# A change to a kernel

A Trainium2 kernel in Tile. Each change is traced through the code before it is run; then its result is given, and at the end why.

## The inputs

The reference program's inputs, by name, type and shape:

~~~text
x: float32 [4, 512, 128, 64]
L0_conv_ln_attn_g: float32 [8192]
L0_conv_ln_attn_b: float32 [8192]
L0_conv_ln_freq_g: float32 [8192]
L0_conv_ln_freq_b: float32 [8192]
L0_conv_ln_time_g: float32 [8192]
L0_conv_ln_time_b: float32 [8192]
L0_conv_Wk: float32 [8192, 64]
L0_conv_Wv: float32 [8192, 64]
L0_conv_Wr: float32 [8192, 64]
L0_conv_Wo: float32 [64, 8192]
L0_conv_w_decay: float32 [64]
L0_conv_freq_W: float32 [64, 64, 3]
L0_conv_freq_b: float32 [64]
L0_conv_time_W: float32 [8192, 1, 3]
L0_conv_time_b: float32 [8192]
L0_conv_time_ln_g: float32 [8192]
L0_conv_time_ln_b: float32 [8192]
L0_conv_ffn_W1: float32 [64, 256]
L0_conv_ffn_b1: float32 [256]
L0_conv_ffn_W2: float32 [256, 64]
L0_conv_ffn_b2: float32 [64]
L1_conv_w_real: float32 [64, 128, 128]
L1_conv_w_imag: float32 [64, 128, 128]
~~~

## The kernel

This version passes the check below.

~~~python
from contextlib import ExitStack
import numpy as np
import concourse.bass as bass
import concourse.tile as tile
from concourse import mybir
from concourse.masks import make_identity
from concourse._compat import with_exitstack
F32 = mybir.dt.float32
AF = mybir.ActivationFunctionType
ALU = mybir.AluOpType
PSUM = bass.MemoryType.PSUM
DRAM = bass.MemoryType.DRAM
P = 128
T = 512
NF = 128
H = 64
D = NF * H
NCH = D // P
SL = 512
NS = D // SL
NPR = NCH // 2
NT = T // P
S = 64
FF = 4 * H
M = 128
KMA = 25
HALO = KMA // 2
MODES = np.concatenate([np.arange(0, M, 2), np.arange(1, M, 2)])
EPS = 1e-5
G1, B1, G2, B2, G3, B3, TB, G4, B4, W0, W1, W2 = range(12)
@with_exitstack
def conv_seq_kernel(
    ctx: ExitStack,
    tc: tile.TileContext,
    x: bass.AP,
    xt: bass.AP,
    vecs: bass.AP,
    wkvr: bass.AP,
    wo: bass.AP,
    wdec: bass.AP,
    wconv: bass.AP,
    fbias: bass.AP,
    w1: bass.AP,
    fb1: bass.AP,
    w2: bass.AP,
    fb2: bass.AP,
    wri: bass.AP,
    dft: bass.AP,
    dfte: bass.AP,
    idft: bass.AP,
    avg: bass.AP,
    avgh: bass.AP,
    out: bass.AP,
):
    B = x.shape[0]
    dram = ctx.enter_context(tc.tile_pool(name="dram", bufs=1, space=DRAM))
    x4 = [dram.tile([T, D], F32, tag=f"x4_{b}", name=f"x4_{b}") for b in range(B)]
    layer0(tc, dram, x, xt, vecs, wkvr, wo, wdec, wconv, fbias, w1, fb1, w2, fb2, x4)
    layer1(tc, x4, wri, dft, dfte, idft, avg, avgh, out)
@with_exitstack
def layer0(ctx, tc, dram, x, xt, vecs, wkvr, wo, wdec, wconv, fbias, w1, fb1, w2, fb2, x4):
    nc = tc.nc
    B = x.shape[0]
    x2d = [dram.tile([NCH, P, T], F32, tag=f"x2_{b}", name=f"x2_{b}") for b in range(B)]
    tod = [dram.tile([NCH, P, T], F32, tag=f"to_{b}", name=f"to_{b}") for b in range(B)]
    cgd = dram.tile([NCH, P], F32, tag="cgd", name="cgd")
    const = ctx.enter_context(tc.tile_pool(name="const", bufs=1))
    fr = ctx.enter_context(tc.tile_pool(name="fr", bufs=3))
    bk = ctx.enter_context(tc.tile_pool(name="bk", bufs=2))
    rowp = ctx.enter_context(tc.tile_pool(name="rowp", bufs=1))
    tiny = ctx.enter_context(tc.tile_pool(name="tiny", bufs=2))
    ps_a = ctx.enter_context(tc.tile_pool(name="ps_a", bufs=1, space=PSUM))
    ps_c = ctx.enter_context(tc.tile_pool(name="ps_c", bufs=1, space=PSUM))
    ps_s = ctx.enter_context(tc.tile_pool(name="ps_s", bufs=1, space=PSUM))
    ps_m = ctx.enter_context(tc.tile_pool(name="ps_m", bufs=1, space=PSUM))
    ps_p = ctx.enter_context(tc.tile_pool(name="ps_p", bufs=1, space=PSUM))
    def two(pool, tag):
        return pool.tile([P, 2, SL], F32, tag=tag, name=tag)
    ident = const.tile([P, P], F32, name="ident")
    make_identity(nc, ident)
    mhalf = const.tile([P, NT], F32, name="mhalf")
    nc.gpsimd.memset(mhalf, -0.5)
    ones = const.tile([P, 32], F32, name="ones")
    nc.gpsimd.memset(ones, 1.0)
    pick = const.tile([P, 2], F32, name="pick")
    nc.gpsimd.memset(pick, 0.0)
    for q in range(4):
        nc.gpsimd.memset(pick[32 * q : 32 * q + 1, q % 2 : q % 2 + 1], 1.0 / D)
    onesd = const.tile([P, 1], F32, name="onesd")
    nc.gpsimd.memset(onesd, 1.0 / D)
    def load(name, src):
        t = const.tile(list(src.shape), F32, name=name)
        nc.scalar.dma_start(t, src)
        return t
    vec = load("vec", vecs)
    wc_sb = load("wc_sb", wconv)
    dec = load("dec", wdec)
    fb_sb = load("fb_sb", fbias)
    w1_sb = load("w1_sb", w1)
    fb1_sb = load("fb1_sb", fb1)
    w2_sb = load("w2_sb", w2)
    fb2_sb = load("fb2_sb", fb2)
    sel = const.tile([P, 2, 2, S], F32, name="sel")
    for k in range(2):
        for i in range(2):
            nc.vector.tensor_copy(sel[:, k, i, :], ident[:, k * S : (k + 1) * S])
    nc.scalar.activation(dec, dec, AF.Exp)
    nc.scalar.activation(dec, dec, AF.Exp, scale=-1.0)
    decb = const.tile([P, T], F32, name="decb")
    nc.vector.tensor_copy(decb, dec.to_broadcast([P, T]))
    cb = const.tile([P, NCH], F32, name="cb")
    cgr = const.tile([P, NCH // 4, P], F32, name="cgr")
    tb_all = const.tile([P, NCH], F32, name="tb_all")
    fix = const.tile([P, NCH, 2], F32, name="fix")
    def prepare():
        cg = tiny.tile([P, NCH], F32, tag="t0", name="cg", bufs=1)
        pc = two(ps_c, "c")
        for k, v in ((0, B2), (1, G2)):
            o = pc[:, k, :]
            nc.tensor.matmul(o[:, 0:NCH], lhsT=wc_sb[:, 0:P], rhs=vec[:, v, :], start=True, stop=True)
            nc.tensor.matmul(
                o[0:H, 1:NCH], lhsT=wc_sb[H:P, P:], rhs=vec[H:P, v, 0 : NCH - 1], start=False, stop=True,
                skip_group_check=True,
            )
            nc.tensor.matmul(
                o[H:P, 0 : NCH - 1], lhsT=wc_sb[0:H, P:], rhs=vec[0:H, v, 1:NCH], start=False, stop=True,
                skip_group_check=True,
            )
        nc.vector.tensor_scalar(cb, pc[:, 0, 0:NCH], fb_sb, None, ALU.add)
        nc.vector.tensor_scalar_mul(cg, pc[:, 1, 0:NCH], -1.0)
        pg = two(ps_c, "c")
        nc.tensor.transpose(pg[0:NCH, 0, 0:P], cg, ident)
        cgt = tiny.tile([NCH, P], F32, tag="cgt", name="cgt", bufs=1)
        nc.vector.tensor_copy(cgt, pg[0:NCH, 0, 0:P])
        nc.scalar.dma_start(cgd, cgt)
        cg4 = cgd.rearrange("(i q) p -> q i p", q=4)
        for q in range(4):
            nc.scalar.dma_start(cgr[32 * q : 32 * q + 1, :, :], cg4[q : q + 1])
        t0 = tiny.tile([P, NCH], F32, tag="t0", name="t0", bufs=1)
        t1 = tiny.tile([P, NCH], F32, tag="t1", name="t1", bufs=1)
        nc.vector.tensor_tensor(t0, vec[:, W0, :], vec[:, B3, :], ALU.mult)
        nc.vector.tensor_tensor(t1, vec[:, W1, :], vec[:, B3, :], ALU.mult)
        nc.vector.tensor_tensor(t1, t1, t0, ALU.add)
        nc.vector.tensor_scalar_mul(fix[:, :, 0], t1, -1.0)
        nc.vector.tensor_scalar_mul(fix[:, :, 1], t0, -1.0)
        nc.vector.tensor_tensor(tb_all, vec[:, W2, :], vec[:, B3, :], ALU.mult)
        nc.vector.tensor_tensor(tb_all, tb_all, t1, ALU.add)
        nc.vector.tensor_tensor(tb_all, tb_all, vec[:, TB, :], ALU.add)
        for k in (W0, W1, W2):
            nc.vector.tensor_tensor(vec[:, k, :], vec[:, k, :], vec[:, G3, :], ALU.mult)
    sums = {}
    def rsqrt(rs, var):
        nc.gpsimd.tensor_scalar(rs, var, EPS, None, ALU.add)
        nc.gpsimd.tensor_tensor(rs, rs, mhalf, ALU.pow)
    def cols(name):
        return tiny.tile([P, NT], F32, tag=name, name=name)
    def spread(ps, col):
        for t in range(NT):
            nc.tensor.matmul(
                ps[:, t * P : (t + 1) * P], lhsT=col[:, t : t + 1].to_broadcast([P, P]), rhs=ident,
                start=True, stop=True,
            )
    def add_up(st, i, pair, squares, first, last):
        for j in range(2):
            for k, src in ((0, pair), (1, squares)):
                q = 2 * j + k
                nc.tensor.matmul(
                    st[32 * q : 32 * q + 32, :], lhsT=ones, rhs=src[:, j, :],
                    start=first, stop=last,
                )
    def finish(st, ps, tag):
        s_sb = rowp.tile([P, SL], F32, tag="s", name="s_sb")
        nc.scalar.copy(s_sb, st)
        pm = ps()
        for t in range(NT):
            nc.tensor.matmul(
                pm[:, 0, 2 * t : 2 * t + 2], lhsT=s_sb[:, t * P : (t + 1) * P], rhs=pick,
                start=True, stop=True,
            )
        me = tiny.tile([P, NT, 2], F32, tag=f"me{tag}", name="me")
        nc.vector.tensor_copy(me.rearrange("p t k -> p (t k)"), pm[:, 0, 0 : 2 * NT])
        return me[:, :, 0], me[:, :, 1]
    def moments(mean, square, tag):
        var, rs, mrs = cols(f"var{tag}"), cols(f"rs{tag}"), cols(f"mrs{tag}")
        nc.vector.tensor_tensor(var, mean, mean, ALU.mult)
        nc.vector.tensor_tensor(var, square, var, ALU.subtract)
        rsqrt(rs, var)
        nc.vector.tensor_tensor(mrs, mean, rs, ALU.mult)
        return rs, mrs
    def rows(ps, a, b, names):
        pb = ps()
        spread(pb[:, 0, :], a)
        spread(pb[:, 1, :], b)
        both = rowp.tile([P, 2, SL], F32, tag=names, name=names)
        nc.scalar.copy(both, pb)
        return both[:, 0, :], both[:, 1, :]
    def pair_of(row):
        return row.unsqueeze(1).to_broadcast([P, 2, SL])
    def load_x(b, i):
        xp = fr.tile([P, 2, SL], F32, tag="xp", name="xp")
        nc.sync.dma_start(xp, xt[b, 2 * i : 2 * i + 2].rearrange("c p t -> p c t"))
        return xp
    def c_bank():
        return two(ps_c, "c")
    attention = {}
    carried = {}
    causal = {}
    free_s = [True]
    def project(b):
        pa = two(ps_m, "m") if b == 1 else two(ps_a, "a")
        if b == 0:
            psum_w = two(ps_m, "m")
            psum_q = ps_p.tile([P, SL], F32, tag="p", name="psum_q")
            st = ps_s.tile([P, SL], F32, tag="s", name="st")
        else:
            stt = rowp.tile([P, NT, NS, 6], F32, tag="stt", name="stt")
        waiting = None
        for i in range(NPR):
            first, last = i == 0, i == NPR - 1
            wq = fr.tile([P, 2, 4 * S + 1], F32, tag="wq", name="wq")
            nc.sync.dma_start(wq[:, :, 0 : 4 * S], wkvr[2 * i : 2 * i + 2].rearrange("c p s -> p c s"))
            xp = load_x(b, i)
            if b == 0:
                nc.gpsimd.memset(wq[:, :, 4 * S :], 1.0)
                for j in range(2):
                    c = 2 * i + j
                    at = dict(start=c == 0, stop=c == NCH - 1)
                    w = wq[:, j, :]
                    nc.tensor.matmul(psum_w[:, 0, 0:2], lhsT=w[:, 0:P], rhs=vec[:, G1 : B1 + 1, c], **at)
                    nc.tensor.matmul(psum_w[0:S, 1, 0:2], lhsT=w[:, P : P + S], rhs=vec[:, G1 : B1 + 1, c], **at)
                    nc.tensor.matmul(psum_q[S:P, 0 : S + 1], lhsT=w[:, P + S : P + 2 * S], rhs=w[:, P + S :], **at)
                sq1 = bk.tile([P, 2, SL], F32, tag="sq", name="sq1", bufs=3)
                nc.scalar.activation(sq1, xp, AF.Square)
                if waiting is not None:
                    add_up(st, *waiting, i == 1, False)
                waiting = i, xp, sq1
            else:
                s, h = i // 2, i % 2 * 2
                xk = fr.tile([P, 2, SL], F32, tag="xk", name="xk", bufs=2)
                nc.sync.dma_start(
                    xk, x[b, h * P : (h + 2) * P, s * SL : (s + 1) * SL].rearrange("(t p) d -> p t d", p=P)
                )
                for t in range(2):
                    nc.vector.bn_stats(stt[:, h + t, s, :], xk[:, t, :])
            for j in range(2):
                w = wq[:, j, 0 : 3 * S]
                nc.vector.tensor_scalar_mul(w, w, vec[:, G1, 2 * i + j : 2 * i + j + 1])
            for j in range(2):
                for k in range(2):
                    nc.tensor.matmul(
                        pa[:, k, :], lhsT=wq[:, j, k * P : (k + 1) * P], rhs=xp[:, j, :],
                        start=first and j == 0, stop=last and j == 1,
                    )
                yield 1.0
        if b == 0:
            add_up(st, *waiting, False, True)
        kvrg = rowp.tile([P, 2, SL], F32, tag="kvrg", name="kvrg")
        nc.scalar.copy(kvrg, pa)
        if b == 0:
            attention[b] = kvrg, st, psum_w, psum_q
        else:
            attention[b] = kvrg, stt
    def attend_and_convolve(b):
        kvrg, *left = attention.pop(b)
        rs, sq = cols("rs1"), cols("sq1")
        mean = cols("mean1")
        var = cols("var1")
        if b == 0:
            st, psum_w, psum_q = left
            m1, s1 = finish(st, c_bank, 1)
            nc.vector.tensor_copy(mean, m1)
            nc.vector.tensor_copy(sq, s1)
            nc.vector.tensor_tensor(var, mean, mean, ALU.mult)
            nc.vector.tensor_tensor(var, sq, var, ALU.subtract)
        else:
            stt, = left
            mv = tiny.tile([P, NT, 2], F32, tag="mv", name="mv")
            for t in range(NT):
                nc.vector.bn_aggr(mv[:, t, :], stt[:, t, :, :])
            nc.vector.tensor_copy(mean, mv[:, :, 0])
            nc.vector.tensor_tensor(sq, mean, mean, ALU.mult)
            nc.vector.tensor_tensor(sq, sq, mv[:, :, 1], ALU.add)
            nc.vector.tensor_copy(var, mv[:, :, 1])
        rsqrt(rs, var)
        if b == 0:
            w_sb = const.tile([P, 2, 2], F32, name="w_sb")
            nc.vector.tensor_copy(w_sb[:, 0, :], psum_w[:, 0, 0:2])
            nc.vector.tensor_copy(w_sb[0:S, 1, :], psum_w[0:S, 1, 0:2])
            pw = two(ps_c, "c")
            for q, (k, n) in enumerate(((0, P), (1, P), (0, S))):
                nc.tensor.matmul(
                    pw[:, 0, 2 * q : 2 * q + 2], lhsT=sel[0:n, k, :, :].rearrange("p i s -> p (i s)"),
                    rhs=w_sb[0:n, q // 2, :], start=True, stop=True,
                )
            gw = sums["gw"] = const.tile([P, 3], F32, name="gw")
            bw = sums["bw"] = const.tile([P, 3], F32, name="bw")
            pw3 = pw[:, 0, 0:6].rearrange("p (q k) -> p q k", k=2)
            nc.vector.tensor_scalar_mul(gw, pw3[:, :, 0], -1.0)
            nc.vector.tensor_copy(bw, pw3[:, :, 1])
            qo = sums["qo"] = const.tile([P, S + 1], F32, name="qo")
            nc.vector.tensor_copy(qo[S:P, 0:S], psum_q[S:P, 0:S])
            nc.vector.tensor_scalar_mul(qo[S:P, S:], psum_q[S:P, S : S + 1], 1.0 / D)
        gw, bw, qo = sums["gw"], sums["bw"], sums["qo"]
        rb, mb = rows(c_bank, rs, mean, "rm")
        yield CHAIN
        pk = two(ps_a, "a")
        for k in range(2):
            nc.tensor.matmul(
                pk[:, k, :], lhsT=sel[:, k, :, :].rearrange("p i s -> p (i s)"), rhs=kvrg[:, 0, :],
                start=True, stop=True,
            )
        kv = fr.tile([P, 2, SL], F32, tag="x1", name="kv")
        for k in range(2):
            nc.vector.scalar_tensor_tensor(kv[:, k, :], mb, gw[:, k : k + 1], pk[:, k, :], ALU.mult, ALU.add)
            nc.vector.tensor_tensor(kv[:, k, :], kv[:, k, :], rb, ALU.mult)
        pr = two(ps_a, "a")
        nc.tensor.matmul(
            pr[:, 0, :], lhsT=sel[0:S, 0, :, :].rearrange("p i s -> p (i s)"), rhs=kvrg[0:S, 1, :],
            start=True, stop=True,
        )
        nc.vector.tensor_scalar(kv[:, 1, :], kv[:, 1, :], bw[:, 1:2], None, ALU.add)
        nc.vector.scalar_tensor_tensor(kv[:, 0, :], kv[:, 0, :], bw[:, 0:1], kv[:, 1, :], ALU.add, ALU.mult)
        yield CHAIN
        state = rowp.tile([P, SL], F32, tag="state", name="state")
        nc.vector.tensor_tensor_scan(state, decb, kv[:, 0, :], 0.0, ALU.mult, ALU.add)
        rg = rowp.tile([P, SL], F32, tag="rg", name="rg")
        nc.vector.scalar_tensor_tensor(rg, mb, gw[:, 2:3], pr[:, 0, :], ALU.mult, ALU.add)
        nc.vector.tensor_tensor(rg, rg, rb, ALU.mult)
        nc.scalar.activation(rg, rg, AF.Sigmoid, bias=bw[:, 2:3])
        rst = rowp.tile([P, SL], F32, tag="rst", name="rst")
        nc.vector.tensor_tensor(rst, rg, state, ALU.mult)
        yield CHAIN
        pq = two(ps_c, "c")
        nc.tensor.matmul(pq[S:P, 0, :], lhsT=qo[S:P, 0:S], rhs=rst[S:P, :], start=True, stop=True)
        hs = rowp.tile([P, SL], F32, tag="rg", name="hs")
        nc.vector.scalar_tensor_tensor(hs[S:P, :], kvrg[S:P, 1, :], 2.0, pq[S:P, 0, :], ALU.mult, ALU.add)
        nc.vector.tensor_tensor(hs[S:P, :], hs[S:P, :], rst[S:P, :], ALU.mult)
        pe = two(ps_a, "a")
        for t in range(NT):
            tt = slice(t * P, (t + 1) * P)
            nc.tensor.matmul(pe[:, 0, t : t + 1], lhsT=rst[S:P, tt], rhs=qo[S:P, S:], start=True, stop=True)
            nc.tensor.matmul(pe[:, 1, t : t + 1], lhsT=hs[S:P, tt], rhs=onesd[S:P, :], start=True, stop=True)
        mean2 = cols("mean2")
        nc.vector.tensor_tensor(mean2, pe[:, 0, 0:NT], mean, ALU.add)
        nc.vector.tensor_tensor(sq, pe[:, 1, 0:NT], sq, ALU.add)
        rs, mrs = moments(mean2, sq, 2)
        rb, mb = rows(c_bank, rs, mrs, "rm")
        yield CHAIN
        st = ps_s.tile([P, SL], F32, tag="s", name="st")
        free_s[0] = False
        x1s, zs, waiting = {}, {}, {}
        def attend(i):
            xp = load_x(b, i)
            wo_sb = fr.tile([P, P], F32, tag="wo", name="wo_sb")
            nc.sync.dma_start(wo_sb, wo[:, i, :])
            at = two(ps_a, "a")
            for j in range(2):
                js = slice(j * S, (j + 1) * S)
                nc.tensor.matmul(at[:, j, :], lhsT=wo_sb[js, :], rhs=rst[js, :], start=True, stop=True)
            x1 = x1s[i] = fr.tile([P, 2, SL], F32, tag="x1", name="x1")
            nc.vector.tensor_tensor(x1, at, xp, ALU.add)
            z = zs[i] = fr.tile([P, 2, SL], F32, tag="z", name="z", bufs=4)
            for j in range(2):
                c = 2 * i + j
                nc.vector.scalar_tensor_tensor(z[:, j, :], x1[:, j, :], vec[:, G2, c : c + 1], rb, ALU.mult, ALU.mult)
        def convolve(i):
            z = zs[i]
            cv = two(ps_m, "m") if b > 0 and i % 2 else c_bank()
            for j in range(2):
                q = (2 * i + j) % 4 * 32
                nc.tensor.matmul(
                    cv[:, j, :], lhsT=cgr[q : q + 1, i // 2, :], rhs=mb[q : q + 1, :], start=True, stop=False
                )
            for j in range(2):
                if 2 * i + j > 0:
                    prev = z[:, 0, :] if j else zs[i - 1][:, 1, :]
                    nc.tensor.matmul(cv[0:H, j, :], lhsT=wc_sb[H:P, P:], rhs=prev[H:P, :], start=False,
                                     stop=False)
                if 2 * i + j < NCH - 1:
                    after = zs[i + 1][:, 0, :] if j else z[:, 1, :]
                    nc.tensor.matmul(cv[H:P, j, :], lhsT=wc_sb[0:H, P:], rhs=after[0:H, :], start=False,
                                     stop=False)
            for j in range(2):
                nc.tensor.matmul(cv[:, j, :], lhsT=wc_sb[:, 0:P], rhs=z[:, j, :], start=False, stop=True)
            for j in range(2):
                c = 2 * i + j
                nc.scalar.activation(cv[:, j, :], cv[:, j, :], AF.Gelu_apprx_tanh, bias=cb[:, c : c + 1])
            x2 = two(bk, "x2")
            nc.vector.tensor_tensor(x2, cv, x1s.pop(i), ALU.add)
            nc.gpsimd.dma_start(x2d[b][2 * i : 2 * i + 2].rearrange("c p t -> p c t"), x2)
            sq2 = bk.tile([P, 2, SL], F32, tag="sq", name="sq2", bufs=3)
            nc.scalar.activation(sq2, x2, AF.Square)
            zs.pop(i - 1, None)
            waiting[i] = x2, sq2
        for i in range(NPR + 3):
            if i > 2:
                add_up(st, i - 3, *waiting.pop(i - 3), i == 3, i == NPR + 2)
            if 1 < i < NPR + 2:
                convolve(i - 2)
                yield 5.0
            if i < NPR:
                attend(i)
            yield 2.0
        mean3, sq3 = finish(st, lambda: two(ps_a, "a"), 3)
        free_s[0] = True
        carried[b] = rows(c_bank, *moments(mean3, sq3, 3), "rm3")
    def fetch(tag, src, b, i):
        t = bk.tile([P, 2, SL + 2], F32, tag=tag, name=tag, bufs=3 if tag == "kx" else 2)[:, :, 0:SL]
        nc.sync.dma_start(t, src[b][2 * i : 2 * i + 2].rearrange("c p t -> p c t"))
        return t
    def convolve_time(b):
        rb, mb = carried.pop(b)
        st = two(ps_a, "a")[:, 0, :] if b == B - 1 else ps_p.tile([P, SL], F32, tag="p", name="st4")
        waiting = {}
        for i in range(NPR + 2):
            if i > 1:
                add_up(st, i - 2, *waiting.pop(i - 2), i == 2, i == NPR + 1)
            if i < NPR:
                x2 = fetch("kx", x2d, b, i)
                xr = two(bk, "kd")
                nc.vector.tensor_tensor(xr, x2, pair_of(rb), ALU.mult)
                xh = bk.tile([P, 2, SL + 2], F32, tag="kh", name="xh")
                nc.gpsimd.memset(xh[:, :, 0:2], 0.0)
                nc.vector.tensor_tensor(xh[:, :, 2:], xr, pair_of(mb), ALU.subtract)
                to = bk.tile([P, 2, SL], F32, tag="k3", name="to", bufs=3)
                for j in range(2):
                    c = slice(2 * i + j, 2 * i + j + 1)
                    nc.scalar.activation(
                        to[:, j, :], xh[:, j, 2:], AF.Identity, bias=tb_all[:, c], scale=vec[:, W2, c]
                    )
                    for k, w in ((1, W1), (0, W0)):
                        nc.vector.scalar_tensor_tensor(
                            to[:, j, :], xh[:, j, k : SL + k], vec[:, w, c], to[:, j, :], ALU.mult, ALU.add
                        )
                cc = slice(2 * i, 2 * i + 2)
                nc.vector.tensor_tensor(to[:, :, 0:2], to[:, :, 0:2], fix[:, cc, :], ALU.add)
                nc.gpsimd.dma_start(tod[b][cc].rearrange("c p t -> p c t"), to)
                sq = bk.tile([P, 2, SL], F32, tag="sq4", name="sq4", bufs=2)
                nc.scalar.activation(sq, to, AF.Square)
                waiting[i] = to, sq
            yield 1.0
        mean, sq = finish(st, c_bank, 4)
        rs, mrs = moments(mean, sq, 4)
        causal[b] = rows(c_bank, rs, mrs, "rm" if b == B - 1 else "rm4")
    def feed_forward(b):
        rb, mb = causal.pop(b)
        def residual(i):
            x2 = fetch("kx", x2d, b, i)
            to = fetch("kh", tod, b, i)
            d = two(bk, "kd")
            nc.vector.tensor_tensor(d, to, pair_of(rb), ALU.mult)
            nc.vector.tensor_tensor(d, d, pair_of(mb), ALU.subtract)
            x3 = bk.tile([P, 2, SL], F32, tag="k3", name="x3", bufs=3)
            for j in range(2):
                c = slice(2 * i + j, 2 * i + j + 1)
                nc.scalar.activation(d[:, j, :], d[:, j, :], AF.Identity, bias=vec[:, B4, c], scale=vec[:, G4, c])
            nc.vector.tensor_tensor(x3, d, x2, ALU.add)
            return x3
        x3s = {0: residual(0)}
        mids, x4s, obs = {}, {}, {}
        def widen(c, m):
            x3 = x3s[c // 2][:, c % 2, :]
            pm = c_bank() if m else two(ps_m, "m")
            for h in range(2):
                hs = slice(h * H, (h + 1) * H)
                nc.tensor.matmul(
                    pm[:, h, :], lhsT=w1_sb[hs, m * P : (m + 1) * P], rhs=x3[hs, :], start=True, stop=True
                )
            mid = mids[c, m] = bk.tile([P, 2, SL], F32, tag="mid", name="mid", bufs=4)
            nc.scalar.activation(mid, pm, AF.Gelu_apprx_tanh, bias=fb1_sb[:, m : m + 1])
        def narrow(c):
            pa = ps_p.tile([P, SL], F32, tag="p", name="pa")
            for m in range(2):
                mid = mids.pop((c, m))
                for h in range(2):
                    nc.tensor.matmul(
                        pa[h * H : (h + 1) * H, :], lhsT=w2_sb[:, m, :], rhs=mid[:, h, :],
                        start=(m == 0), stop=(m == 1),
                    )
            x4t = x4s[c] = bk.tile([P, SL], F32, tag="x4t", name="x4t", bufs=3)
            nc.vector.scalar_tensor_tensor(x4t, pa, fb2_sb, x3s[c // 2][:, c % 2, :], ALU.add, ALU.add)
            if c % 2:
                x3s.pop(c // 2)
        def store(c):
            x4t = x4s.pop(c)
            pool, tag = (ps_s, "s") if free_s[0] else (ps_p, "p")
            pt = pool.tile([P, NT, P], F32, tag=tag, name="pt")
            for t in range(NT):
                nc.tensor.transpose(pt[:, t, :], x4t[:, t * P : (t + 1) * P], ident)
            s = c // 4
            if c % 4 == 0:
                obs[s] = bk.tile([P, NT, SL], F32, tag="ob", name="ob")
            nc.scalar.copy(obs[s][:, :, c % 4 * P : (c % 4 + 1) * P], pt)
            if c % 4 == 3:
                nc.gpsimd.dma_start(
                    x4[b][:, s * SL : (s + 1) * SL].rearrange("(t p) d -> p t d", p=P), obs.pop(s)
                )
        for c in range(NCH + 2):
            if c < NCH:
                widen(c, 0)
                widen(c, 1)
            if c % 2 == 0 and c // 2 + 1 < NPR:
                x3s[c // 2 + 1] = residual(c // 2 + 1)
            yield 2.0
            if 0 < c <= NCH:
                narrow(c - 1)
            if c > 1:
                store(c - 2)
            yield 2.5
    CHAIN = 2.0
    def run(stage, b):
        for weight in stage(b):
            yield weight / whole[stage]
    def in_turn(*pairs):
        at, running = [0.0, 0.0], [None, None]
        def step(k):
            n = int(at[k])
            stage, b = pairs[n][k]
            if running[k] is None:
                if stage in needed and b not in needed[stage]:
                    return False
                running[k] = run(stage, b)
            share = next(running[k], None)
            if share is None:
                running[k] = None
                at[k] = n + 1.0
            else:
                at[k] = min(at[k] + share, n + 0.999)
            return True
        while min(at) < len(pairs):
            n = int(min(at))
            k = 1 if at[1] < at[0] + pairs[n][2] else 0
            if at[k] >= len(pairs) or not step(k):
                step(1 - k)
    def nothing(b):
        yield 1.0
    J, A, C, F = project, attend_and_convolve, convolve_time, feed_forward
    needed = {A: attention, C: carried, F: causal}
    whole = {J: 2.0 * NPR, A: 4 * CHAIN + 7.0 * NPR + 6.0, C: NPR + 2.0, F: 4.5 * (NCH + 2), nothing: 1.0}
    with tc.manual_schedule(engines={nc.tensor.engine}):
        for _ in project(0):
            pass
        prepare()
        in_turn(
            ((A, 0), (J, 1), -0.08),
            ((A, 1), (C, 0), 0.06),
            ((J, 2), (F, 0), 0.06),
            ((A, 2), (C, 1), 0.06),
            ((J, 3), (F, 1), 0.06),
            ((A, 3), (C, 2), 0.06),
            ((C, 3), (F, 2), -0.08),
            ((nothing, 3), (F, 3), 0.0),
        )
@with_exitstack
def layer1(ctx, tc, x4, wri, dft, dfte, idft, avg, avgh, out):
    nc = tc.nc
    B = len(x4)
    CG = 4
    G = 2
    const = ctx.enter_context(tc.tile_pool(name="const1", bufs=1))
    spec = ctx.enter_context(tc.tile_pool(name="spec", bufs=1))
    io = ctx.enter_context(tc.tile_pool(name="io", bufs=2))
    ps = ctx.enter_context(tc.tile_pool(name="ps", bufs=4, space=PSUM))
    def load(name, src):
        t = const.tile(list(src.shape), F32, name=name)
        nc.scalar.dma_start(t, src)
        return t
    dft_sb = load("dft_sb", dft)
    dfte_sb = load("dfte_sb", dfte)
    idft_sb = load("idft_sb", idft)
    avg_sb = load("avg_sb", avg)
    avgh_sb = load("avgh_sb", avgh)
    def bank(tag):
        return ps.tile([P, SL], F32, tag=tag, name=tag)
    def by_c(row):
        return row.rearrange("p (a c l) -> p a l c", c=H, l=2)
    def by_n(row):
        return row.rearrange("p (a l c) -> p a l c", c=H, l=2)
    def evacuate(i, dst, src):
        if i % 2:
            nc.scalar.copy(dst, src)
        else:
            nc.vector.tensor_copy(dst, src)
    def slab(b, s):
        xin = io.tile([P, NT, SL], F32, tag="xin", name="xin", bufs=3)
        nc.sync.dma_start(
            xin, x4[b][:, s * SL : (s + 1) * SL].rearrange("(c p) d -> p c d", p=P)
        )
        return xin
    def transform(b, xf):
        for s in range(NS):
            c = slice(s * SL, (s + 1) * SL)
            xin = slab(b, s)
            edge = io.tile([H, SL], F32, tag="edge", name="edge")
            for r in range(2):
                nc.gpsimd.dma_start(edge[32 * r : 32 * r + HALO, :], x4[b][0:HALO, c])
                nc.gpsimd.dma_start(edge[32 * r + HALO : 32 * r + 2 * HALO, :], x4[b][T - HALO : T, c])
            uv = []
            for op in (ALU.add, ALU.subtract):
                t = io.tile([P, 2, SL], F32, tag=f"uv{len(uv)}", name="uv")
                nc.vector.tensor_tensor(t, xin[:, 0:2, :], xin[:, 2:4, :], op)
                uv.append(t)
            pf = [bank("a"), bank("a")]
            for r in range(2):
                at = slice(32 * r, 32 * r + 2 * HALO)
                for h in range(2):
                    hs = slice(h * H, (h + 1) * H)
                    nc.tensor.matmul(pf[r][hs, :], lhsT=dfte_sb[at, hs], rhs=edge[at, :], start=True, stop=False)
            for r in range(2):
                for i in range(2):
                    for h in range(2):
                        nc.tensor.matmul(
                            pf[r][h * H : (h + 1) * H, :], lhsT=dft_sb[:, h, i, r, :], rhs=uv[h][:, i, :],
                            start=False, stop=(i == 1),
                        )
            for r in range(2):
                nc.scalar.copy(by_c(xf[:, r, c]), by_n(pf[r]))
    def mix(xf):
        xc = xf.rearrange("p b r (a c l) -> p b r a c l", c=H, l=2)
        for g in range(H // CG):
            w = io.tile([P, CG, 3, M], F32, tag="w", name="w")
            nc.sync.dma_start(w[:, :, 0:2, :], wri[:, g * CG : (g + 1) * CG, :, :])
            nc.gpsimd.tensor_scalar(w[:, :, 2, :], w[:, :, 1, :], -1.0, 0.0, ALU.mult, ALU.add)
            for q in range(CG // 2):
                c0 = g * CG + 2 * q
                py = [bank("b"), bank("b")]
                for r in range(2):
                    for j in range(2):
                        o = py[r][:, j * G * NF : (j + 1) * G * NF]
                        nc.tensor.matmul(
                            o, lhsT=w[:, 2 * q + j, r, :], rhs=xc[:, :, 0, :, c0 + j, :], start=True,
                            stop=False,
                        )
                        nc.tensor.matmul(
                            o, lhsT=w[:, 2 * q + j, 2 if r == 0 else 0, :], rhs=xc[:, :, 1, :, c0 + j, :],
                            start=False, stop=True,
                        )
                for r in range(2):
                    for b in range(G):
                        evacuate(
                            b,
                            xc[:, b, r, :, c0 : c0 + 2, :],
                            py[r].rearrange("p (c b a l) -> p b a c l", c=2, b=G, l=2)[:, b],
                        )
    def invert(b, xf):
        halves = {}
        def waves(s):
            c = slice(s * SL, (s + 1) * SL)
            out = []
            for i in range(2):
                eo = [bank("a"), bank("a")]
                for r in range(2):
                    for h in range(2):
                        hs = slice(h * H, (h + 1) * H)
                        nc.tensor.matmul(
                            eo[h], lhsT=idft_sb[hs, r, i, :], rhs=xf[hs, r, c],
                            start=(r == 0), stop=(r == 1),
                        )
                even = io.tile([P, SL], F32, tag="even", name="even")
                nc.scalar.copy(even, eo[0])
                pm = io.tile([P, 2, SL], F32, tag=f"uv{i}", name="pm")
                for k, op in enumerate((ALU.add, ALU.subtract)):
                    nc.vector.tensor_tensor(pm[:, k, :], even, eo[1], op)
                out.append(pm)
            halves[s] = out
        def trends(s):
            c = slice(s * SL, (s + 1) * SL)
            xin = slab(b, s)
            halo = io.tile([P, SL], F32, tag="halo", name="halo")
            for j in range(NT):
                at = 32 * j
                if j > 0:
                    nc.sync.dma_start(halo[at : at + HALO, :], x4[b][j * P - HALO : j * P, c])
                    at += HALO
                if j + 1 < NT:
                    nc.sync.dma_start(halo[at : at + HALO, :], x4[b][(j + 1) * P : (j + 1) * P + HALO, c])
            po = [bank("b") for _ in range(NT)]
            for j in range(NT):
                nc.tensor.matmul(po[j], lhsT=avg_sb[:, j, :], rhs=xin[:, j, :], start=True, stop=False)
            for j in range(NT):
                at = slice(32 * j, 32 * j + (HALO if j in (0, NT - 1) else 2 * HALO))
                nc.tensor.matmul(po[j], lhsT=avgh_sb[at, :], rhs=halo[at, :], start=False, stop=True)
            pm = halves.pop(s)
            for j in range(NT):
                nc.vector.tensor_tensor(by_n(xin[:, j, :]), by_n(po[j]), by_c(pm[j % 2][:, j // 2, :]), ALU.add)
            nc.scalar.dma_start(out[b, :, c].rearrange("(c p) d -> p c d", p=P), xin)
        for s in range(NS + 1):
            if s < NS:
                waves(s)
            if s > 0:
                trends(s - 1)
    with tc.manual_schedule(engines={nc.tensor.engine}):
        for b0 in range(0, B, G):
            xf = spec.tile([P, G, 2, D], F32, tag="xf", name="xf")
            for b in range(G):
                transform(b0 + b, xf[:, b, :, :])
            mix(xf)
            for b in range(G):
                invert(b0 + b, xf[:, b, :, :])
def _constants():
    a = np.zeros((T, T))
    for t in range(T):
        for s in range(t - HALO, t + KMA - HALO):
            a[t, min(max(s, 0), T - 1)] += 1.0 / KMA
    around = np.zeros((T, T))
    for t in range(T):
        for s in range(t - HALO, t + KMA - HALO):
            around[t, s % T] += 1.0 / KMA
    k, n = MODES, np.arange(T)
    angle = 2.0 * np.pi * ((k[:, None] * n[None, :]) % T) / T
    waves = np.stack([np.cos(angle), -np.sin(angle)])
    dft = waves @ (np.eye(T) - around)
    dft = np.stack([dft[:, :H, : T // 2], dft[:, H:, : T // 2]])
    at = np.concatenate([np.arange(HALO), np.arange(T - HALO, T)])
    edge = (waves @ (around - a))[:, :, at]
    dfte = np.zeros((2, 32, M))
    dfte[:, : 2 * HALO] = edge.transpose(0, 2, 1)
    weight = np.where(k == 0, 1.0, 2.0)[:, None] / T
    idft = waves * weight
    idft[1, k == 0] = 0.0
    tiles = [slice(i * P, (i + 1) * P) for i in range(NT)]
    avg = np.stack([a[s, s].T for s in tiles], axis=1)
    avgh = np.zeros((NT, 32, P))
    for j, s in enumerate(tiles):
        at = [t for t in range(s.start - HALO, s.start) if t >= 0]
        at += [t for t in range(s.stop, s.stop + HALO) if t < T]
        avgh[j, : len(at)] = a[s][:, at].T
    c = {
        "dft": dft.transpose(3, 0, 1, 2).reshape(2, P, 2, 2, H).transpose(1, 2, 0, 3, 4),
        "dfte": dfte.reshape(2 * 32, M),
        "idft": idft[:, :, : T // 2].reshape(2, M, 2, P).transpose(1, 0, 2, 3),
        "avg": avg,
        "avgh": avgh.reshape(P, P),
    }
    return {n: v.astype(np.float32) for n, v in c.items()}
def _inputs(x, i):
    def cols(v):
        return v.reshape(NCH, P).T
    time_w = i["time_W"].reshape(D, 3)
    vecs = [i[n] for n in ("ln_attn_g", "ln_attn_b", "ln_freq_g", "ln_freq_b", "ln_time_g")]
    vecs += [i[n] for n in ("ln_time_b", "time_b", "time_ln_g", "time_ln_b")]
    vecs += [time_w[:, k] for k in range(3)]
    wkvr = np.concatenate([i["Wk"], i["Wv"], i["Wr"], i["Wo"].T], axis=1)
    wo = i["Wo"].reshape(S, NPR, 2, P).transpose(2, 0, 1, 3)
    taps = i["freq_W"].transpose(2, 1, 0)
    wconv = np.zeros((P, 3 * H), np.float32)
    for a in range(2):
        for b in range(2):
            wconv[a * H : (a + 1) * H, b * H : (b + 1) * H] = taps[a - b + 1]
    wconv[H:, 2 * H :] = taps[0]
    wconv[:H, 2 * H :] = taps[2]
    b = x.shape[0]
    a = {
        "x": x.reshape(b, T, D),
        "xt": x.reshape(b, T, D).transpose(0, 2, 1).reshape(b, NCH, P, T),
        "vecs": np.stack([cols(v) for v in vecs], axis=1),
        "wkvr": wkvr.reshape(NCH, P, 4 * S),
        "wo": wo.reshape(P, NPR, P),
        "wdec": np.concatenate([i["w_decay"]] * 2)[:, None],
        "wconv": wconv,
        "fbias": np.concatenate([i["freq_b"]] * 2)[:, None],
        "w1": np.concatenate([i["ffn_W1"]] * 2, axis=0),
        "fb1": i["ffn_b1"].reshape(2, P).T,
        "w2": i["ffn_W2"].reshape(2, P, H).transpose(1, 0, 2),
        "fb2": np.concatenate([i["ffn_b2"]] * 2)[:, None],
        "wri": np.stack([i["w_real"], i["w_imag"]], axis=2)[:, MODES][..., MODES].transpose(1, 0, 2, 3),
        **_constants(),
    }
    return {n: np.ascontiguousarray(v) for n, v in a.items()}
def kernel(**inputs):
    import concourse.bacc as _bacc
    from concourse.bass_utils import run_bass_kernel_spmd as _run
    given = {n.split("_conv_", 1)[-1]: np.asarray(v) for n, v in inputs.items()}
    x = given.pop("x")
    arrays = _inputs(x, given)
    nc = _bacc.Bacc("TRN2", target_bir_lowering=False, num_devices=1)
    args = [nc.dram_tensor(f"in_{n}", v.shape, F32, kind="ExternalInput").ap() for n, v in arrays.items()]
    args.append(nc.dram_tensor("out_0", (x.shape[0], T, D), F32, kind="ExternalOutput").ap())
    with tile.TileContext(nc) as tc:
        conv_seq_kernel(tc, *args)
    r = _run(nc, [{f"in_{n}": v for n, v in arrays.items()}], core_ids=[0])
    return r.results[0]["out_0"].reshape(x.shape)
~~~

## The check

Each version is built for the chip and then run in the instruction-level simulator with its race detector on. The run must end, and the outputs must be finite and agree with the reference within bounds. A version can fail by a data race, a semaphore race, a deadlock, NaN or inf, wrong values, a read of memory that it has not written, or a refusal by the build. The simulator fills memory that was never written with NaN and refuses most reads of bytes that still belong to an earlier tile. Tile gives a tile its slot at its first write; tiles of one tag take their slots in the order in which the code first writes them, while other ready work may be reordered; a deadlock over slots is found when the kernel is built. The race detector takes semaphore waits and drains, with what follows from them, as order. Queue order serves between TensorE's matmuls and transposes, except in the row-tile case below; on another engine it does not order a compute instruction's write after an earlier compute instruction's read, whatever the distance. It also counts as data races, when nothing orders them, two engines on one PSUM bank and 32-partition quadrant, reads included; two matmuls from different row tiles of one tiling mode into one bank and quadrant; and two Pool instructions in which different Q7 cores both read or both write the same 16 partitions, the cores being counted from each operand's start partition. A wait on an engine's compute instruction covers its earlier compute instructions. Most reads of SBUF or PSUM bytes last written under another tensor's name are refused, padding included.

## Change 1, to the kernel above

~~~diff
--- before.py
+++ after.py
@@ -168,10 +168,11 @@
                     st[32 * q : 32 * q + 32, :], lhsT=ones, rhs=src[:, j, :],
                     start=first, stop=last,
                 )
-    def finish(st, ps, tag):
+    def finish(st, tag):
         s_sb = rowp.tile([P, SL], F32, tag="s", name="s_sb")
         nc.scalar.copy(s_sb, st)
-        pm = ps()
+        yield CHAIN
+        pm = c_bank()
         for t in range(NT):
             nc.tensor.matmul(
                 pm[:, 0, 2 * t : 2 * t + 2], lhsT=s_sb[:, t * P : (t + 1) * P], rhs=pick,
@@ -202,9 +203,11 @@
         return xp
     def c_bank():
         return two(ps_c, "c")
-    attention = {}
+    projected = {}
+    scanned = {}
     carried = {}
     causal = {}
+    begin = {}
     free_s = [True]
     def project(b):
         pa = two(ps_m, "m") if b == 1 else two(ps_a, "a")
@@ -229,7 +232,7 @@
                     nc.tensor.matmul(psum_w[:, 0, 0:2], lhsT=w[:, 0:P], rhs=vec[:, G1 : B1 + 1, c], **at)
                     nc.tensor.matmul(psum_w[0:S, 1, 0:2], lhsT=w[:, P : P + S], rhs=vec[:, G1 : B1 + 1, c], **at)
                     nc.tensor.matmul(psum_q[S:P, 0 : S + 1], lhsT=w[:, P + S : P + 2 * S], rhs=w[:, P + S :], **at)
-                sq1 = bk.tile([P, 2, SL], F32, tag="sq", name="sq1", bufs=3)
+                sq1 = bk.tile([P, 2, SL], F32, tag="sq", name="sq1")
                 nc.scalar.activation(sq1, xp, AF.Square)
                 if waiting is not None:
                     add_up(st, *waiting, i == 1, False)
@@ -257,17 +260,17 @@
         kvrg = rowp.tile([P, 2, SL], F32, tag="kvrg", name="kvrg")
         nc.scalar.copy(kvrg, pa)
         if b == 0:
-            attention[b] = kvrg, st, psum_w, psum_q
+            projected[b] = kvrg, st, psum_w, psum_q
         else:
-            attention[b] = kvrg, stt
-    def attend_and_convolve(b):
-        kvrg, *left = attention.pop(b)
+            projected[b] = kvrg, stt
+    def scan(b):
+        kvrg, *left = projected.pop(b)
         rs, sq = cols("rs1"), cols("sq1")
         mean = cols("mean1")
         var = cols("var1")
         if b == 0:
             st, psum_w, psum_q = left
-            m1, s1 = finish(st, c_bank, 1)
+            m1, s1 = yield from finish(st, 1)
             nc.vector.tensor_copy(mean, m1)
             nc.vector.tensor_copy(sq, s1)
             nc.vector.tensor_tensor(var, mean, mean, ALU.mult)
@@ -301,7 +304,7 @@
             nc.vector.tensor_copy(qo[S:P, 0:S], psum_q[S:P, 0:S])
             nc.vector.tensor_scalar_mul(qo[S:P, S:], psum_q[S:P, S : S + 1], 1.0 / D)
         gw, bw, qo = sums["gw"], sums["bw"], sums["qo"]
-        rb, mb = rows(c_bank, rs, mean, "rm")
+        rb, mb = rows(c_bank, rs, mean, "rm3")
         yield CHAIN
         pk = two(ps_a, "a")
         for k in range(2):
@@ -309,7 +312,7 @@
                 pk[:, k, :], lhsT=sel[:, k, :, :].rearrange("p i s -> p (i s)"), rhs=kvrg[:, 0, :],
                 start=True, stop=True,
             )
-        kv = fr.tile([P, 2, SL], F32, tag="x1", name="kv")
+        kv = two(fr, "x1") if b == 0 else fr.tile([P, 2, SL], F32, tag="xk", name="kv", bufs=2)
         for k in range(2):
             nc.vector.scalar_tensor_tensor(kv[:, k, :], mb, gw[:, k : k + 1], pk[:, k, :], ALU.mult, ALU.add)
             nc.vector.tensor_tensor(kv[:, k, :], kv[:, k, :], rb, ALU.mult)
@@ -320,14 +323,14 @@
         )
         nc.vector.tensor_scalar(kv[:, 1, :], kv[:, 1, :], bw[:, 1:2], None, ALU.add)
         nc.vector.scalar_tensor_tensor(kv[:, 0, :], kv[:, 0, :], bw[:, 0:1], kv[:, 1, :], ALU.add, ALU.mult)
+        rg = rowp.tile([P, SL], F32, tag="rg", name="rg")
+        nc.vector.scalar_tensor_tensor(rg, mb, gw[:, 2:3], pr[:, 0, :], ALU.mult, ALU.add)
         yield CHAIN
         state = rowp.tile([P, SL], F32, tag="state", name="state")
         nc.vector.tensor_tensor_scan(state, decb, kv[:, 0, :], 0.0, ALU.mult, ALU.add)
-        rg = rowp.tile([P, SL], F32, tag="rg", name="rg")
-        nc.vector.scalar_tensor_tensor(rg, mb, gw[:, 2:3], pr[:, 0, :], ALU.mult, ALU.add)
         nc.vector.tensor_tensor(rg, rg, rb, ALU.mult)
         nc.scalar.activation(rg, rg, AF.Sigmoid, bias=bw[:, 2:3])
-        rst = rowp.tile([P, SL], F32, tag="rst", name="rst")
+        rst = rowp.tile([P, SL], F32, tag="rst", name="rst", bufs=2)
         nc.vector.tensor_tensor(rst, rg, state, ALU.mult)
         yield CHAIN
         pq = two(ps_c, "c")
@@ -344,8 +347,11 @@
         nc.vector.tensor_tensor(mean2, pe[:, 0, 0:NT], mean, ALU.add)
         nc.vector.tensor_tensor(sq, pe[:, 1, 0:NT], sq, ALU.add)
         rs, mrs = moments(mean2, sq, 2)
+        scanned[b] = rst, rs, mrs
+        yield CHAIN
+    def attend_and_convolve(b):
+        rst, rs, mrs = scanned.pop(b)
         rb, mb = rows(c_bank, rs, mrs, "rm")
-        yield CHAIN
         st = ps_s.tile([P, SL], F32, tag="s", name="st")
         free_s[0] = False
         x1s, zs, waiting = {}, {}, {}
@@ -388,28 +394,29 @@
             x2 = two(bk, "x2")
             nc.vector.tensor_tensor(x2, cv, x1s.pop(i), ALU.add)
             nc.gpsimd.dma_start(x2d[b][2 * i : 2 * i + 2].rearrange("c p t -> p c t"), x2)
-            sq2 = bk.tile([P, 2, SL], F32, tag="sq", name="sq2", bufs=3)
+            sq2 = bk.tile([P, 2, SL], F32, tag="sq", name="sq2")
             nc.scalar.activation(sq2, x2, AF.Square)
             zs.pop(i - 1, None)
             waiting[i] = x2, sq2
         for i in range(NPR + 3):
-            if i > 2:
-                add_up(st, i - 3, *waiting.pop(i - 3), i == 3, i == NPR + 2)
+            if i < NPR:
+                attend(i)
+                yield 1.0
             if 1 < i < NPR + 2:
                 convolve(i - 2)
                 yield 5.0
-            if i < NPR:
-                attend(i)
-            yield 2.0
-        mean3, sq3 = finish(st, lambda: two(ps_a, "a"), 3)
-        free_s[0] = True
-        carried[b] = rows(c_bank, *moments(mean3, sq3, 3), "rm3")
+            if i > 2:
+                add_up(st, i - 3, *waiting.pop(i - 3), i == 3, i == NPR + 2)
+                yield 1.0
+        begin[attend_and_convolve], free_s[0] = b + 1, True
+        mean3, sq3 = yield from finish(st, 3)
+        carried[b] = moments(mean3, sq3, 3)
     def fetch(tag, src, b, i):
         t = bk.tile([P, 2, SL + 2], F32, tag=tag, name=tag, bufs=3 if tag == "kx" else 2)[:, :, 0:SL]
         nc.sync.dma_start(t, src[b][2 * i : 2 * i + 2].rearrange("c p t -> p c t"))
         return t
     def convolve_time(b):
-        rb, mb = carried.pop(b)
+        rb, mb = rows(c_bank, *carried.pop(b), "rm" if b == B - 1 else "rm3")
         st = two(ps_a, "a")[:, 0, :] if b == B - 1 else ps_p.tile([P, SL], F32, tag="p", name="st4")
         waiting = {}
         for i in range(NPR + 2):
@@ -433,17 +440,17 @@
                             to[:, j, :], xh[:, j, k : SL + k], vec[:, w, c], to[:, j, :], ALU.mult, ALU.add
                         )
                 cc = slice(2 * i, 2 * i + 2)
-                nc.vector.tensor_tensor(to[:, :, 0:2], to[:, :, 0:2], fix[:, cc, :], ALU.add)
+                nc.gpsimd.tensor_tensor(to[:, :, 0:2], to[:, :, 0:2], fix[:, cc, :], ALU.add)
                 nc.gpsimd.dma_start(tod[b][cc].rearrange("c p t -> p c t"), to)
                 sq = bk.tile([P, 2, SL], F32, tag="sq4", name="sq4", bufs=2)
                 nc.scalar.activation(sq, to, AF.Square)
                 waiting[i] = to, sq
             yield 1.0
-        mean, sq = finish(st, c_bank, 4)
-        rs, mrs = moments(mean, sq, 4)
-        causal[b] = rows(c_bank, rs, mrs, "rm" if b == B - 1 else "rm4")
+        begin[convolve_time] = b + 1
+        mean, sq = yield from finish(st, 4)
+        causal[b] = moments(mean, sq, 4)
     def feed_forward(b):
-        rb, mb = causal.pop(b)
+        rb, mb = rows(c_bank, *causal.pop(b), "rm4")
         def residual(i):
             x2 = fetch("kx", x2d, b, i)
             to = fetch("kh", tod, b, i)
@@ -507,49 +514,52 @@
             if c > 1:
                 store(c - 2)
             yield 2.5
-    CHAIN = 2.0
-    def run(stage, b):
-        for weight in stage(b):
-            yield weight / whole[stage]
+    CHAIN = 6.0
+    LEAD = 0.12
+    def run(b, *stages):
+        for stage in stages:
+            for weight in stage(b):
+                yield weight
     def in_turn(*pairs):
         at, running = [0.0, 0.0], [None, None]
         def step(k):
             n = int(at[k])
-            stage, b = pairs[n][k]
+            b, whole, *stages = pairs[n][k]
             if running[k] is None:
-                if stage in needed and b not in needed[stage]:
+                first = stages[0]
+                if first in needed and b not in needed[first] or begin.get(first, b) < b:
                     return False
-                running[k] = run(stage, b)
-            share = next(running[k], None)
-            if share is None:
+                running[k] = run(b, *stages)
+            weight = next(running[k], None)
+            if weight is None:
                 running[k] = None
                 at[k] = n + 1.0
             else:
-                at[k] = min(at[k] + share, n + 0.999)
+                at[k] = min(at[k] + weight / whole, n + 0.999)
             return True
         while min(at) < len(pairs):
-            n = int(min(at))
-            k = 1 if at[1] < at[0] + pairs[n][2] else 0
+            k = 1 if at[1] < at[0] + LEAD else 0
             if at[k] >= len(pairs) or not step(k):
                 step(1 - k)
     def nothing(b):
         yield 1.0
-    J, A, C, F = project, attend_and_convolve, convolve_time, feed_forward
-    needed = {A: attention, C: carried, F: causal}
-    whole = {J: 2.0 * NPR, A: 4 * CHAIN + 7.0 * NPR + 6.0, C: NPR + 2.0, F: 4.5 * (NCH + 2), nothing: 1.0}
-    with tc.manual_schedule(engines={nc.tensor.engine}):
+    J, Z, A, C, F = project, scan, attend_and_convolve, convolve_time, feed_forward
+    begin.update({A: 0, C: 0})
+    needed = {A: scanned, C: carried, F: causal}
+    j, z, a, c, f = 2.0 * NPR, 4 * CHAIN, 7.0 * NPR + CHAIN, NPR + 2.0 + CHAIN, 4.5 * (NCH + 2)
+    with tc.manual_schedule(engines={nc.tensor.engine, nc.vector.engine}):
         for _ in project(0):
             pass
         prepare()
         in_turn(
-            ((A, 0), (J, 1), -0.08),
-            ((A, 1), (C, 0), 0.06),
-            ((J, 2), (F, 0), 0.06),
-            ((A, 2), (C, 1), 0.06),
-            ((J, 3), (F, 1), 0.06),
-            ((A, 3), (C, 2), 0.06),
-            ((C, 3), (F, 2), -0.08),
-            ((nothing, 3), (F, 3), 0.0),
+            ((0, z + CHAIN + a, Z, A), (1, j + z, J, Z)),
+            ((0, c, C), (1, a, A)),
+            ((0, f, F), (2, j + z, J, Z)),
+            ((1, c, C), (2, a, A)),
+            ((1, f, F), (3, j + z, J, Z)),
+            ((2, c, C), (3, a, A)),
+            ((2, f, F), (3, c, C)),
+            ((3, f, F), (3, 1.0, nothing)),
         )
 @with_exitstack
 def layer1(ctx, tc, x4, wri, dft, dfte, idft, avg, avgh, out):
~~~

### Trace

1. The diff in order.
 - `finish` loses its `ps` argument, writes `s_sb`, yields `CHAIN`, then takes `c_bank()` for `pm`. Touches rowp tag "s" and PSUM tag "c".
 - `attention` becomes `projected`/`scanned`, and `begin` is new.
 - `sq1` and `sq2` drop from 3 buffers to 2.
 - `scan` is split off. Its rows use "rm3", `kv` uses "xk" for b > 0, the first write of `rg` moves up, and `rst` gets 2 buffers.
 - The loop of `attend_and_convolve` becomes attend, convolve, add_up, each with a yield.
 - `rows` for carried and causal values move to the consumers, with tags "rm3", "rm" and "rm4".
 - The `fix` add moves to Pool.
 - `in_turn` gets `LEAD = 0.12`, multi-stage entries and a `begin` gate. `CHAIN` is 6.0, and VectorE joins the manual order.

2. `sq2` and `x2` with two buffers. At trip i, `convolve(i - 2)` writes number i-2 while number i-3 awaits `add_up`, so two are live. At i = 3 these are 1 and 0, then 0 is consumed. At i = 4, number 2 takes the slot of 0. At i = 34 only number 31 is left. For `sq1`, `add_up` of the previous pair follows each write, so again two are live. Closed by `add_up(st, i - 3, ...)` in the same trip.

3. Attend now comes before convolve. `x1` then has i-2, i-1 and i live, and tag "x1" has 3 buffers. `z` needs i-3 for `zs[i - 1]` inside `convolve(i - 2)`, so i-3 to i are live, against `bufs=4`. Trip 31 still has 28 to 31. It fits exactly.

4. "xk" for `kv`: `scan(1)` runs after J 1 in the same stream, so the `xk` tiles have had their `bn_stats`. For b = 0 `kv` takes "x1" before A 0 does. `rst` with 2 buffers: `scan(1)` writes its own while A 0 reads the first. `scan(2)` comes after A 1 in its stream, and A 0 is over by then.

5. Pool add on `to[:, :, 0:2]`: all operands are SBUF and fp32, so no PSUM is involved. Tile supplies the semaphores against the VectorE writes before it. `fix` was written in `prepare()`. Legal.

6. "rm3" shared by Z and C, one buffer. Z 1 ends entry 0 of stream 1, and C 0 starts entry 1 of stream 0. At `at[0]` = 0.999 stream 1 is preferred below 1.119, and only A 1 can be held by `begin`, so Z 1 is complete. Z 2 and Z 3 are separated from C 1 and C 2 likewise. "rm4" is used only by F, in one stream.

7. Can two `finish` calls overlap on rowp tag "s", which has one slot? The tile is written at `nc.scalar.copy(s_sb, st)`, then `yield CHAIN`, and its last readers are the `pm` matmuls with `lhsT=s_sb[...]`. Between them the other stream may be traced. Entry 1 pairs C 0 (stream 0, whole 40) with A 1 (stream 1, whole 230), and each ends in a `finish`.

8. The numbers for entry 1. With NPR = 32, c = 32 + 2 + 6 = 40 and the C 0 loop yields 34 times, so `at[0]` reaches 1 + 34/40 = 1.85. The A 1 loop yields 32 (attend), 160 (convolve) and 32 (add_up), which is 224 of 230. Stream 0 is stepped only when `at[1] >= at[0] + 0.12`, that is 1.97.
 - After weight 223, `at[1]` = 1.9696, below 1.97, so stream 1 steps.
 - After weight 224, `at[1]` = 1.9739, so stream 0 steps. C 0 sets `begin`, enters `finish(st, 4)`, writes its `s_sb` and yields 6. The cap gives `at[0]` = 1.999.
 - The threshold is now 2.119. Stream 1 steps: A 1 enters `finish(st, 3)`, requests its own `s_sb` and copies into it. `at[1]` = 1.999.
 - 1.999 < 2.119, so stream 1 steps again: A 1 emits its `pm` matmuls reading its own `s_sb`, then `moments`, and ends at 2.0.
 - 2.0 < 2.119, so about eleven J 2 steps follow. Its gate is open, since J is in neither `needed` nor `begin`.
 - Only then does stream 0 step and emit the `pm` matmuls of C 0, which read C 0's `s_sb`.

9. The waits this leaves. Tag "s" in rowp has one buffer, and C 0's tile is written first. A 1's ScalarE copy needs that slot, which is released only after C 0's four `pm` matmuls. TensorE is under `manual_schedule`, so its order is the traced one: A 1's `pm` matmuls, J 2's matmuls, then C 0's `pm` matmuls. A 1's `pm` matmuls need A 1's `s_sb`, hence the copy. The cycle is: copy of A 1 → release by C 0's matmuls → A 1's matmuls ahead of them on TensorE → copy of A 1.

10. Is there a way out? ScalarE may be reordered, but tiles of one tag are first written in code order, and C 0's copy precedes A 1's. `s_sb` is declared as `rowp.tile([P, SL], F32, tag="s", name="s_sb")` in a pool with `bufs=1`, so no second slot exists. Rounding does not matter: 1.9696 and 1.9739 lie well away from 1.97. Could A 1 be late enough for the order to change? Its entry starts at 1.0 exactly and the pacing rule holds throughout. The `begin` gate for A 1 opens before stream 0 leaves entry 0, as A 0 sets it before its own `finish`. The old `finish` had no yield, so its read followed its write without interleaving. The cycle stands.

11. Remaining places, briefly. PSUM tag "s": A 0's `st` is copied in the same step that sets `begin`, so A 1's `st` can follow. Entries 3 and 5 pair C with A again and repeat the pattern of step 8. `rst` adds 2 KiB per partition, while `sq` gives back 4 KiB, so space does not grow there.

12. Weighing: no data race or bad operand was found. The single "s" slot across the new yield gives a cycle fixed by trace order, independent of timing and found when the kernel is built. The forecast is a slot deadlock, met before any value is computed.

Verdict before the run: it deadlocks (chance of passing: 4 in 100).

### Result

The version deadlocked.

~~~text
DeadlockException: Deadlock detected!
Tile xh_2860 (needed by I-2861, InstMemset from kernel.py::430) is waiting for a slot of tag 'kh' of pool 'bk' (bufs=2); all of that tag's slots are held by xh_2756, xh_2806.
Tile wo_sb_1246 (needed by I-1247, InstDMACopy from kernel.py::361) is waiting for a slot of tag 'wo' of pool 'fr' (bufs=3); all of that tag's slots are held by wo_sb_1179, wo_sb_1193, wo_sb_1205.
Tile wq_966 (needed by I-967, InstDMACopy from kernel.py::224) is waiting for a slot of tag 'wq' (without tag= or offset=, a tile's tag is its name) of pool 'fr' (bufs=3); all of that tag's slots are held by wq_924, wq_938, wq_952.
Tile xp_968 (needed by I-969, InstDMACopy from kernel.py::202) is waiting for a slot of tag 'xp' (without tag= or offset=, a tile's tag is its name) of pool 'fr' (bufs=3); all of that tag's slots are held by xp_926, xp_940, xp_954.
Tile m_922 (needed by I-934, InstMatmult from kernel.py::253) is waiting for a slot of tag 'm' (without tag= or offset=, a tile's tag is its name) of pool 'ps_m' (bufs=1); all of that tag's slots are held by m_149.
Tile xk_1018 (needed by I-1019, InstDMACopy from kernel.py::243) is waiting for a slot of tag 'xk' (without tag= or offset=, a tile's tag is its name) of pool 'fr' (bufs=2); all of that tag's slots are held by xk_984, xk_998.
If the tiles on a line above must be live at the same time, raise bufs= for their tag or give some of them another tag.
  line 789, in kernel: with tile.TileContext(nc) as tc:
~~~

## Trying a fix

`m_922` is `pa` of `project(1)`; `m_149`, `psum_w` of `project(0)`, holds the only slot of tag 'm'. With `LEAD = 0.12`, J 1 is traced before Z 0. Its `pa` matmul waits for the `w_sb` copies. VectorE, newly in the manual order, runs them only after the copy of `me`, whose `pm` matmuls follow J 1 on TensorE. `psum_w` must be emptied before `in_turn`, which keeps the lead. Two printed places leave similar cycles: steps 8 and 9 find the single `s_sb` slot, which needs a second. In entry 6, F 2 keeps two `x3` when it writes a third, while C 3 keeps `to` tiles for later `add_up` calls, against three 'k3' slots; C 3 can take the finished A 3's 'z' slots.

~~~diff
--- before.py
+++ after.py
@@ -170,5 +170,5 @@
                 )
     def finish(st, tag):
-        s_sb = rowp.tile([P, SL], F32, tag="s", name="s_sb")
+        s_sb = rowp.tile([P, SL], F32, tag="s", name="s_sb", bufs=2)
         nc.scalar.copy(s_sb, st)
         yield CHAIN
@@ -261,5 +261,8 @@
         nc.scalar.copy(kvrg, pa)
         if b == 0:
-            projected[b] = kvrg, st, psum_w, psum_q
+            w_sb = const.tile([P, 2, 2], F32, name="w_sb")
+            nc.vector.tensor_copy(w_sb[:, 0, :], psum_w[:, 0, 0:2])
+            nc.vector.tensor_copy(w_sb[0:S, 1, :], psum_w[0:S, 1, 0:2])
+            projected[b] = kvrg, st, w_sb, psum_q
         else:
             projected[b] = kvrg, stt
@@ -270,5 +273,5 @@
         var = cols("var1")
         if b == 0:
-            st, psum_w, psum_q = left
+            st, w_sb, psum_q = left
             m1, s1 = yield from finish(st, 1)
             nc.vector.tensor_copy(mean, m1)
@@ -287,7 +290,4 @@
         rsqrt(rs, var)
         if b == 0:
-            w_sb = const.tile([P, 2, 2], F32, name="w_sb")
-            nc.vector.tensor_copy(w_sb[:, 0, :], psum_w[:, 0, 0:2])
-            nc.vector.tensor_copy(w_sb[0:S, 1, :], psum_w[0:S, 1, 0:2])
             pw = two(ps_c, "c")
             for q, (k, n) in enumerate(((0, P), (1, P), (0, S))):
@@ -430,5 +430,8 @@
                 nc.gpsimd.memset(xh[:, :, 0:2], 0.0)
                 nc.vector.tensor_tensor(xh[:, :, 2:], xr, pair_of(mb), ALU.subtract)
-                to = bk.tile([P, 2, SL], F32, tag="k3", name="to", bufs=3)
+                if b == B - 1:
+                    to = fr.tile([P, 2, SL], F32, tag="z", name="to", bufs=4)
+                else:
+                    to = bk.tile([P, 2, SL], F32, tag="k3", name="to", bufs=3)
                 for j in range(2):
                     c = slice(2 * i + j, 2 * i + j + 1)
~~~

The copies out of `psum_w` now precede J 1 on VectorE, so tag 'm' is free. Each stream holds at most one `s_sb`, against two slots. C 3 keeps two `to` in four 'z' slots, and F 2 has 'k3' to itself with three `x3`. The second `s_sb` adds 2 KiB; with `rst` it uses the 4 KiB that `sq` gave back, so the total is the passing kernel's. The remaining risk is another cycle from VectorE's fixed order or a race in the new interleaving. Chance of passing: 79 in 100.

The patched version passed the check.

The run confirms that the patched version passes, though it was not run on a chip. It cures the fault for the check: `psum_w` is emptied before `in_turn`, while `LEAD` and VectorE's manual order stay. The second `s_sb` slot and the 'z' slots for C 3 were not tested alone, so neither cycle is proven by a run. The patch gives up 2 KiB per partition for the second `s_sb` and no printed part of the change.

## Why change 1 failed

The deciding rule is from the code: a manually scheduled engine keeps trace order, so a slot's last reader cannot pass work traced before it on that engine, even when its own operand is ready. In the kernel before the change, offset -0.08 ran A 0 first, `finish` did not yield, and VectorE was free, so the `w_sb` copies could go early.

On a chip. The build stops while the instructions are being ordered, so no program exists and nothing reaches a chip.

The trace in hindsight. The outcome was reached by a wrong cause. Steps 7 to 9 decided it, with the rowp "s" slot in entry 1; the message names no such tag, and the stop comes from "m" in entry 0. Step 1 notes that VectorE joins the manual order, but no step tests it. Step 12 rests its verdict on the single "s" slot, which is not the cycle that the message reports. The recount of step 8 holds (1.85, 1.9696, 1.9739), so that cycle stands in the code, though it was not run alone. The patched version gives it a second slot. No step examines the 'k3' slots that F 2 and C 3 share in entry 6.

To carry over. When a change adds an engine to `manual_schedule` or alters the order of the trace, check for each tag with few slots whether the last readers of its tiles on a manually ordered engine now stand, directly or through another engine, behind work that needs the next tile of the tag.
